# Moving the stream B mask transposes to the end of the preceding B pass, and placing the stream A exponentials after the transposed-block copies

A Trainium2 kernel in raw Bass, reviewed for correctness before it was run.

## The reference

~~~python
import numpy as np
import jax
import jax.numpy as jnp
def _softmax(x, axis=-1):
    return jax.nn.softmax(x, axis=axis)
def _gelu(x):
    return jax.nn.gelu(x, approximate=True)
def _silu(x):
    return jax.nn.silu(x)
def _sigmoid(x):
    return jax.nn.sigmoid(x)
def _layernorm(x, axis=-1, eps=1e-05):
    m = jnp.mean(x, axis=axis, keepdims=True)
    v = jnp.var(x, axis=axis, keepdims=True)
    return (x - m) / jnp.sqrt(v + eps)
def _scatter_add(tgt, idx, src, axis=0):
    return tgt.at[idx].add(src)
def _segment_sum(src, seg, n):
    return jax.ops.segment_sum(src, seg, n)
kernel_name = 'mk_adj_preln_d4_adj_r2_9c8d6e'
def setup_inputs(seed: int=0):
    np.random.seed(seed)
    _w = jnp.asarray
    def _rec_inputs():
        import jax
        import jax.numpy as jnp
        _gk = jax.random.key(seed)
        x = -0.0002928 + 1 * jax.random.normal(jax.random.fold_in(_gk, 1), (16, 512, 256), jnp.float32)
        _w = (1.0 + jnp.arange(512, dtype=jnp.float32)) ** (-0.5)
        _w = _w / _w.mean()
        _pij = jnp.clip(0.00390625 * _w[:, None] * _w[None, :], 0.0, 1.0)
        _a = jax.random.uniform(jax.random.fold_in(_gk, 2), (16, 512, 512)) < _pij
        _a = jnp.logical_or(_a, jnp.eye(512, dtype=bool))
        adj = _a.astype(jnp.int32)
        return (x, adj)
    x, adj = _rec_inputs()
    def _L0_gnn_setup():
        import jax, jax.numpy as jnp
        import numpy as np
        B, N, D = (8, 512, 256)
        NH = 8
        DK = D // NH
        key = jax.random.key(seed)
        ks = jax.random.split(key, 6)
        x = jax.random.normal(ks[0], (B, N, D), dtype=jnp.float32)
        adj = jax.random.randint(ks[1], (B, N, N), 0, 2, dtype=jnp.int32)
        adj = jnp.maximum(adj, jnp.eye(N, dtype=jnp.int32)[None])
        s = 1.0 / np.sqrt(D)
        Wq = jax.random.normal(ks[2], (D, D), dtype=jnp.float32) * s
        Wk = jax.random.normal(ks[3], (D, D), dtype=jnp.float32) * s
        Wv = jax.random.normal(ks[4], (D, D), dtype=jnp.float32) * s
        Wo = jax.random.normal(ks[5], (D, D), dtype=jnp.float32) * s
        return {'x': x, 'adj': adj, 'Wq': Wq, 'Wk': Wk, 'Wv': Wv, 'Wo': Wo}
    _L0_gnn_all = _L0_gnn_setup()
    _L0_gnn_in = {k: v for k, v in _L0_gnn_all.items() if k in ('Wq', 'Wk', 'Wv', 'Wo')}
    del _L0_gnn_all
    def _L1_gnn_setup():
        import jax, jax.numpy as jnp
        import numpy as np
        B, N, DIN, DOUT = (8, 1024, 256, 256)
        key = jax.random.key(seed)
        kx, ka, kw, kb, kattn = jax.random.split(key, 5)
        x = jax.random.normal(kx, (B, N, DIN), dtype=jnp.float32)
        adjacency_matrix = jax.random.randint(ka, (B, N, N), 0, 2, dtype=jnp.int32)
        lim_w = float(np.sqrt(1.0 / DIN))
        W = jax.random.uniform(kw, (DOUT, DIN), minval=-lim_w, maxval=lim_w, dtype=jnp.float32)
        b = jax.random.uniform(kb, (DOUT,), minval=-lim_w, maxval=lim_w, dtype=jnp.float32)
        lim_a = float(np.sqrt(6.0 / (DOUT + DOUT)))
        attn = jax.random.uniform(kattn, (DOUT, DOUT), minval=-lim_a, maxval=lim_a, dtype=jnp.float32)
        return {'x': x, 'adjacency_matrix': adjacency_matrix, 'W': W, 'b': b, 'attn': attn}
    _L1_gnn_all = _L1_gnn_setup()
    _L1_gnn_in = {k: v for k, v in _L1_gnn_all.items() if k in ('W', 'b', 'attn')}
    del _L1_gnn_all
    def _L2_gnn_setup():
        import jax, jax.numpy as jnp
        import numpy as np
        B, N, IN_DIM, OUT_DIM, H = (512, 128, 256, 256, 8)
        D = OUT_DIM // H
        key = jax.random.key(seed)
        k1, k2, k3, k4 = jax.random.split(key, 4)
        x = jax.random.normal(k1, (B, N, IN_DIM), dtype=jnp.float32)
        adj = jax.random.randint(k2, (B, N, N), 0, 2, dtype=jnp.int32)
        W = jax.random.normal(k3, (IN_DIM, OUT_DIM), dtype=jnp.float32) / np.sqrt(IN_DIM).astype(np.float32)
        a = jax.random.normal(k4, (H, 2 * D), dtype=jnp.float32) * 0.1
        return {'x': x, 'adj': adj, 'W': W, 'a': a}
    _L2_gnn_all = _L2_gnn_setup()
    _L2_gnn_in = {k: v for k, v in _L2_gnn_all.items() if k in ('W', 'a')}
    del _L2_gnn_all
    def _L3_gnn_setup():
        import jax, jax.numpy as jnp
        import numpy as np
        ALPHA = 0.2
        def _leaky(x):
            return jnp.where(x >= 0, x, ALPHA * x)
        key = jax.random.key(seed)
        k1, k2, k3, k4 = jax.random.split(key, 4)
        B, N, F_in, F_out = (4, 1024, 256, 256)
        h = jax.random.normal(k1, (B, N, F_in), dtype=jnp.float32)
        W = jax.random.normal(k2, (F_in, F_out), dtype=jnp.float32) * 0.05
        a = jax.random.normal(k3, (2 * F_out, 1), dtype=jnp.float32) * 0.05
        adj = jax.random.randint(k4, (B, N, N), 0, 2, dtype=jnp.int32)
        return {'h': h, 'W': W, 'a': a, 'adj': adj}
    _L3_gnn_all = _L3_gnn_setup()
    _L3_gnn_in = {k: v for k, v in _L3_gnn_all.items() if k in ('W', 'a')}
    del _L3_gnn_all
    return {'x': x, 'adj': adj, 'L0_gnn_Wq': _L0_gnn_in['Wq'], 'L0_gnn_Wk': _L0_gnn_in['Wk'], 'L0_gnn_Wv': _L0_gnn_in['Wv'], 'L0_gnn_Wo': _L0_gnn_in['Wo'], 'L1_gnn_W': _L1_gnn_in['W'], 'L1_gnn_b': _L1_gnn_in['b'], 'L1_gnn_attn': _L1_gnn_in['attn'], 'L2_gnn_W': _L2_gnn_in['W'], 'L2_gnn_a': _L2_gnn_in['a'], 'L3_gnn_W': _L3_gnn_in['W'], 'L3_gnn_a': _L3_gnn_in['a']}
def reference(x, adj, L0_gnn_Wq, L0_gnn_Wk, L0_gnn_Wv, L0_gnn_Wo, L1_gnn_W, L1_gnn_b, L1_gnn_attn, L2_gnn_W, L2_gnn_a, L3_gnn_W, L3_gnn_a):
    import jax
    import jax.numpy as jnp
    def _L0_gnn_ref(x, adj, Wq, Wk, Wv, Wo):
        import jax, jax.numpy as jnp
        import numpy as np
        B, N, D = (8, 512, 256)
        NH = 8
        DK = D // NH
        b, n, d = x.shape
        sqrt_dk = jnp.asarray(np.sqrt(DK), dtype=x.dtype)
        def heads(t):
            return t.reshape(b, n, NH, DK).transpose(0, 2, 1, 3)
        q = heads(x @ Wq)
        k = heads(x @ Wk)
        v = heads(x @ Wv)
        scores = jnp.einsum('bhnd,bhmd->bhnm', q, k) / sqrt_dk
        mask = adj.astype(bool)[:, None]
        scores = jnp.where(mask, scores, -jnp.inf)
        attn = jax.nn.softmax(scores, axis=-1)
        out = jnp.einsum('bhnm,bhmd->bhnd', attn, v)
        out = out.transpose(0, 2, 1, 3).reshape(b, n, d)
        return jax.nn.relu(out) @ Wo
    def _L1_gnn_ref(x, adjacency_matrix, W, b, attn):
        import jax, jax.numpy as jnp
        import numpy as np
        B, N, DIN, DOUT = (8, 1024, 256, 256)
        h = jnp.einsum('bni,oi->bno', x, W) + b
        ha = jnp.einsum('bmi,ij->bmj', h, attn)
        scores = jnp.einsum('bmj,bnj->bmn', ha, h)
        scores = jnp.where(adjacency_matrix == 0, -jnp.inf, scores)
        attn_weights = jax.nn.softmax(scores, axis=-1)
        x_out = jnp.einsum('bmn,bnd->bmd', attn_weights, h)
        return jax.nn.elu(x_out)
    def _L2_gnn_ref(x, adj, W, a):
        import jax, jax.numpy as jnp
        import numpy as np
        B, N, IN_DIM, OUT_DIM, H = (512, 128, 256, 256, 8)
        D = OUT_DIM // H
        b, n, _ = x.shape
        h = (x @ W).reshape(b, n, H, D)
        a1, a2 = (a[:, :D], a[:, D:])
        s_i = jnp.einsum('bnhd,hd->bnh', h, a1)
        s_j = jnp.einsum('bnhd,hd->bnh', h, a2)
        e = s_i[:, :, None, :] + s_j[:, None, :, :]
        e = jax.nn.leaky_relu(e, negative_slope=0.2)
        mask = (adj != 0)[..., None]
        e = jnp.where(mask, e, -jnp.inf)
        alpha = jax.nn.softmax(e, axis=2)
        alpha = jnp.nan_to_num(alpha, nan=0.0)
        out = jnp.einsum('bijh,bjhd->bihd', alpha, h).reshape(b, n, OUT_DIM)
        return jax.nn.elu(out)
    def _L3_gnn_ref(h, W, a, adj):
        import jax, jax.numpy as jnp
        import numpy as np
        ALPHA = 0.2
        def _leaky(x):
            return jnp.where(x >= 0, x, ALPHA * x)
        F_out = W.shape[1]
        Wh = jnp.matmul(h, W)
        Wh_sg = jax.lax.stop_gradient(Wh)
        a1 = a[:F_out, 0]
        a2 = a[F_out:, 0]
        s_i = Wh_sg @ a1
        s_j = Wh_sg @ a2
        e = _leaky(s_i[:, :, None] + s_j[:, None, :])
        e = jnp.where(adj > 0, e, jnp.float32(-9000000000000000.0))
        attention = jax.nn.softmax(e, axis=1)
        h_prime = jnp.einsum('bij,bjf->bif', attention, Wh)
        return _leaky(h_prime)
    h = jnp.maximum(_layernorm(x, axis=-1), 0.0)
    x = x + _L0_gnn_ref(h, adj, L0_gnn_Wq, L0_gnn_Wk, L0_gnn_Wv, L0_gnn_Wo)
    h = jnp.maximum(_layernorm(x, axis=-1), 0.0)
    x = x + _L1_gnn_ref(h, adj, L1_gnn_W, L1_gnn_b, L1_gnn_attn)
    h = jnp.maximum(_layernorm(x, axis=-1), 0.0)
    x = x + _L2_gnn_ref(h, adj, L2_gnn_W, L2_gnn_a)
    h = jnp.maximum(_layernorm(x, axis=-1), 0.0)
    x = x + _L3_gnn_ref(h, L3_gnn_W, L3_gnn_a, adj)
    return x
_drawn_inputs = setup_inputs
def setup_inputs(seed=0):
    import zlib
    import numpy as np
    out = dict(_drawn_inputs(seed))
    spreads = {}
    factors = {}
    for name, (base, spread) in spreads.items():
        noise = np.random.default_rng([zlib.crc32(name.encode()), seed]).standard_normal(out[name].shape)
        drawn = base * np.exp(spread * noise) if base else spread * noise
        out[name] = jnp.asarray(drawn.astype(out[name].dtype))
    for name, factor in factors.items():
        out[name] = (out[name] * factor).astype(out[name].dtype)
    return out
~~~

## The kernel before

This version passed the check below.

Parts that the change does not touch are left out, as marked.

~~~python
import math
from contextlib import ExitStack
import numpy as np
import concourse.bass as bass
from concourse import mybir
F32 = mybir.dt.float32
F32R = mybir.dt.float32r
BF16 = mybir.dt.bfloat16
I32 = mybir.dt.int32
ALU = mybir.AluOpType
ACT = mybir.ActivationFunctionType
AX = mybir.AxisListType
P = 128
BATCH = 16
N = 512
D = 256
H = 8
DK = D // H
NT = N // P
C = D // P
G = P // DK
MASKED = 1e30
EPS = 1e-5
SLOPE = 0.2
L0_BLOCKS = H * NT
BLOCKS = L0_BLOCKS + NT
STACK = 16 * 4 * G
CONSTS = 11
QK_AFTER = 4
STACKING = 16.0
LAG = 3
OUT_AFTER = 3
RING = 4
MATRICES = ["Wq", "Wk", "Wv", "Wo", "W1T", "M1", "W2", "W3"]
class Signal:
    def __init__(self, sem, per):
        self.sem, self.per = sem, per
    def at(self, b, k):
        return b * self.per + k
def later(b, n):
    return not isinstance(b, int) or b >= n
class Stream:
    pass
def interleave(first, second):
    streams = [list(first), list(second)]
    left = [sum(work + wait for *_, work, wait in s) for s in streams]
# ... lines 47 to 56 left out
def steps_a(last=False):
    yield ("A", "turn_norm", 0, 1.0, 2.3)
    for j in range(2):
        yield ("A", "qk", j, 1.3, 0)
    yield ("A", "v", 0, 2.6, STACKING)
    for k in range(L0_BLOCKS + LAG):
        if k < L0_BLOCKS:
            yield ("A", "score0", k, 0.22, 0)
        if k == QK_AFTER - 1:
            for j in range(2, 2 * C):
                yield ("A", "qk", j, 1.3, 0)
        if k >= LAG:
            yield ("A", "turn", k - LAG, 0.5, 0.4)
            if (k - LAG) % G == 0 and k > LAG:
                yield ("A", "pv0", (k - LAG) // G - 1, 0.9, 0)
            if (k - LAG) == G * NT:
                yield ("A", "copy0", 0, 0, 0.3)
            if k - LAG == G * NT + OUT_AFTER - 1:
                yield ("A", "out0", 0, 0.5, 0)
    yield ("A", "pv0", C * NT - 1, 0.9, 0)
    yield ("A", "copy0", C - 1, 0, 0.8)
    yield ("A", "out0", C - 1, 0.47, 1.5)
    yield ("A", "turn_out", 0, 1.0, 2.3)
    yield ("A", "wo", 0, 2.6, 1.3)
    if not last:
        yield ("A", "load_next", 0, 0, 0)
    yield ("A", "stats", 1, 0, 4.0)
    yield ("A", "turn_norm", 1, 1.0, 2.3)
    yield ("A", "h1", 0, 2.6, 1.3)
    for j in range(C):
        yield ("A", "proj1", j, 1.3, 0)
    if not last:
        yield ("A", "stats_next", 0, 0, 1.0)
    for m in range(NT + LAG):
        if m < NT:
            yield ("A", "score1", m, 1.3, 0)
        if m >= LAG:
            yield ("A", "turn", L0_BLOCKS + m - LAG, 0.47, 0.2)
    yield ("A", "pv1", 0, 6.9, 3.5)
    yield ("A", "elu1", 0, 0, 0)
def steps_b():
    yield ("B", "masks", 0, 1.6, 0)
    yield ("B", "stats", 0, 0, 4.0)
    yield ("B", "turn_norm", 0, 1.0, 2.3)
    yield ("B", "sums2", 0, 1.3, 0)
    yield ("B", "v2", 0, 2.6, 1.5)
    yield ("B", "factors", 0, 0.5, 1.5)
    for g in range(G):
        yield ("B", "spread", g, 0.22, 0.3)
    for g in range(G):
        yield ("B", "weights2", g, 0, 0.66)
    for u in range(1, C * NT + 1):
        if u == NT:
            for g in range(G):
# ... lines 111 to 114 left out
                    yield ("B", "weights2", G * u + 2 * half + g, 0, 0.2)
            yield ("B", "pv2", 2 * (u - 1) + half, 0.95, 0)
        if u % NT == 0:
            yield ("B", "copy2", u // NT - 1, 0, 1.2)
            yield ("B", "out2", u // NT - 1, 1, 0 if u == NT else 2.5)
    yield ("B", "elu2", 0, 0, 4.0)
    yield ("B", "stats", 1, 0, 4.0)
    yield ("B", "turn_norm", 1, 1.0, 2.3)
    yield ("B", "sums3", 0, 2.6, 0)
    yield ("B", "v3", 0, 2.6, 1.5)
    for j in range(NT):
        yield ("B", "edges3", j, 0, 1.5)
    yield ("B", "pv3", 0, 7, 2)
    yield ("B", "store", 0, 0, 0)
def build(nc, x, adj, Wq, Wk, Wv, Wo, W1, b1, attn, W2, a2, W3, a3, out):
    x_dram = x.rearrange("b (t p) d -> b p t d", p=P)
    adj_dram = adj.rearrange("b (t p) m -> b p t m", p=P)
    out_dram = out.rearrange("b (t p) d -> b p t d", p=P)
    ctx = ExitStack()
    with ctx:
        def sb(name, shape, dt=F32):
            return ctx.enter_context(nc.sbuf_tensor(name, shape, dt))
        def signal(name, per=1):
            return Signal(ctx.enter_context(nc.semaphore(name)), per)
        ident = sb("ident", [P, P])
        ident_bf = sb("ident_bf", [P, P], BF16)
        pick = sb("pick", [2 * DK, H, P], F32R)
        halves = sb("halves", [P, NT])
# ... lines 143 to 154 left out
        adj_in = sb("adj_in", [P, NT // 2, N], I32)
        mask = [sb(f"mask{s}", [P, NT, N], BF16) for s in range(2)]
        x_mid = [sb(f"x_mid{s}", [P, NT, D]) for s in range(2)]
        A, B = Stream(), Stream()
        for S, name in ((A, "A"), (B, "B")):
# ... lines 160 to 170 left out
            S.pair = ctx.enter_context(nc.psum_tensor(f"{name}_pair", [P, 2 * N], F32))
            S.bank = [ctx.enter_context(nc.psum_tensor(f"{name}_bank{i}", [P, N], F32)) for i in range(2)]
# ... lines 173 to 293 left out
        def batches(engine, steps):
            def run(order, b, s):
                for stream, name, k in order:
                    if (stream, name) not in steps:
                        continue
                    if name.endswith("_next"):
                        steps[stream, name](b + 1, 1 - s, k)
                    elif stream == "A":
                        steps[stream, name](b, s, k)
                    else:
                        steps[stream, name](b - 1, 1 - s, k)
            run([("A", "load_next", 0), ("A", "stats_next", 0)], -1, 1)
            run(interleave(steps_a(), []), 0, 0)
            run(interleave(steps_a(), steps_b()), 1, 1)
            with engine.Fori(1, BATCH // 2 - 1) as i:
                run(interleave(steps_a(), steps_b()), 2 * i, 0)
                run(interleave(steps_a(), steps_b()), 2 * i + 1, 1)
            run(interleave(steps_a(), steps_b()), BATCH - 2, 0)
            run(interleave(steps_a(last=True), steps_b()), BATCH - 1, 1)
            run(interleave([], steps_b()), BATCH, 0)
        dve_passed = ctx.enter_context(nc.semaphore("dve_passed"))
        pool_passed = ctx.enter_context(nc.semaphore("pool_passed"))
        block = ctx.enter_context(nc.Block())
        @block.sync
        def _(sp):
            for i, w in enumerate([Wq, Wk, Wv, Wo, W1, attn, W2, W3]):
                sp.dma_start(raw[:, i, :, :], w.rearrange("(c p) d -> p c d", p=P)).then_inc(weights_in.sem, 16)
            sp.dma_start(t1_bias[:, :], b1.rearrange("(c p) -> p c", p=P), allow_slow_non_contiguous=True
                         ).then_inc(weights_in.sem, 16)
            sp.dma_start(b1_row[:, :], b1.rearrange("(o d) -> o d", o=1).broadcast_to([P, D])).then_inc(weights_in.sem, 16)
            sp.dma_start(raw2[:, 0:2 * D], a2.rearrange("h d -> (h d)").rearrange("(o d) -> o d", o=1).broadcast_to([P, 2 * D])).then_inc(weights_in.sem, 16)
            sp.dma_start(raw2[:, 2 * D:4 * D], a3.rearrange("d o -> o d").broadcast_to([P, 2 * D])).then_inc(weights_in.sem, 16)
            def load(b, s, k):
                if later(b, 1):
                    sp.wait_ge(res0.sem, res0.at(b, 0))
                sp.dma_start(x_in[:, :, :], x_dram[b]).then_inc(x_loaded.sem, 16)
                for half in range(2):
                    if later(b, 1) or half:
                        sp.wait_ge(mask_ready.sem, mask_ready.at(b, half))
                    sp.dma_start(adj_in[:, :, :], adj_dram[b, :, half * 2:half * 2 + 2, :]).then_inc(adj_loaded.sem, 16)
            def stack(b, s, j):
# ... lines 335 to 337 left out
                if j == 0:
                    if later(b, 1):
                        sp.wait_ge(scored.sem, scored.at(b - 1, BLOCKS))
                sp.wait_ge(qk_hi_ok.sem, qk_hi_ok.at(b, j + 1))
# ... lines 342 to 348 left out
        def _(pool):
# ... lines 350 to 362 left out
            pool.affine_select(out=pick_f, in_=pick_f, compare_op=ALU.not_equal, fill=1.0,
                               base=-DK, pattern=[[-1, H], [0, P]], channel_multiplier=1).then_inc(consts.sem, 1)
            pool.tensor_copy(ident_bf[:, :], ident[:, :]).then_inc(consts.sem, 1)
            def load(b, s, k):
                if later(b, 2):
                    pool.wait_ge(mT_psum.sem, mT_psum.at(b - 2, NT))
                for half in range(2):
                    pool.wait_ge(adj_loaded.sem, adj_loaded.at(b, 16 * (half + 1)))
                    pool.sem_inc(pool_passed)
                    pool.tensor_scalar(mask[s][:, half * 2:half * 2 + 2, :], adj_in[:, :, :], -1.0, -MASKED,
                                       ALU.add, ALU.mult).then_inc(mask_ready.sem, 1)
            def rstd(S):
                def stats(b, s, k):
                    pool.wait_ge(S.eps_in.sem, S.eps_in.at(b, k + 1))
                    pool.tensor_tensor(S.rstd[:, :], S.vareps[:, :], halves[:, :], ALU.pow).then_inc(S.rstd_ok.sem, 1)
# ... lines 378 to 386 left out
            batches(pool, {("A", "load_next"): load, ("A", "stats_next"): rstd(A), ("A", "stats"): rstd(A),
                           ("B", "stats"): rstd(B),
                           ("B", "elu2"): edge_mask, ("B", "store"): store})
            pool.wait_ge(stored.sem, stored.at(BATCH - 1, 16))
        @block.tensor
        def _(pe):
            def three(psum, lhs, rhs, first=True, last=True):
                n = len(lhs)
                for c in range(n):
# ... lines 396 to 430 left out
            pe.wait_ge(ready.sem, 1)
            def turn_norm(S, b, k):
                for c in range(C):
                    for t in range(NT):
# ... lines 435 to 440 left out
            def values(S, b, wh, wl):
# ... lines 442 to 444 left out
                return mm
            def turn_norm_a(b, s, k):
                pe.wait_ge(A.normed.sem, A.normed.at(b, k + 1))
                if k == 0:
                    if later(b, 1):
                        pe.wait_ge(y1_ok.sem, y1_ok.at(b - 1, 1))
                turn_norm(A, b, k)
            def qk(b, s, j):
                if j == 0:
                    halves_in(A, b, 1)
# ... lines 455 to 460 left out
            def v(b, s, k):
                pe.wait_ge(qk_hi_ok.sem, qk_hi_ok.at(b, 2))
                pe.wait_ge(qk_lo_ok.sem, qk_lo_ok.at(b, 2))
                values(A, b, w_hi["Wv"], w_lo["Wv"]).then_inc(A.v_psum.sem, 1)
            def score0(b, s, k):
                c, t, g = k // (G * NT), k // G % NT, k % G
                h = G * c + g
# ... lines 468 to 477 left out
                pe.matmul(bank, q_stack[:, h, t * P:(t + 1) * P], k_stack[:, h, :],
                          start=True, stop=True).then_inc(scored.sem, 1)
            def turn(b, s, k):
                pe.wait_ge(exps.sem, exps.at(b, k + 1))
                if k > 0:
# ... lines 483 to 504 left out
            def out0(b, s, c):
                blocks = G * NT * (c + 1) + (OUT_AFTER if c == 0 else 0)
                pe.wait_ge(kept.sem, kept.at(b, blocks))
                pe.wait_ge(A.oT_ok.sem, A.oT_ok.at(b, c + 1))
                turn_back(A.bank[0], A.oT).then_inc(A.o_psum.sem, 1)
            def turn_out(b, s, k):
                pe.wait_ge(A.o_ok.sem, A.o_ok.at(b, C))
                turn_norm(A, b, 1)
            def wo(b, s, k):
                halves_in(A, b, 2)
                values(A, b, w_hi["Wo"], w_lo["Wo"]).then_inc(wo_psum.sem, 1)
            def h1(b, s, k):
                halves_in(A, b, 3)
                values(A, b, w_hi["W1T"], w_lo["W1T"]).then_inc(h1_psum.sem, 1)
            def proj1(b, s, c):
                if c == 0:
                    pe.wait_ge(h1_ok.sem, h1_ok.at(b, 1))
                three(A.pair[:, c * N:(c + 1) * N], cols(w_hi["M1"], w_lo["M1"], c * P, (c + 1) * P),
                      cols(A.hT_hi, A.hT_lo, 0, N)).then_inc(p1_psum.sem, 1)
            def score1(b, s, m):
                if m == 0:
                    pe.wait_ge(p1_hi_ok.sem, p1_hi_ok.at(b, C))
                    pe.wait_ge(p1_lo_ok.sem, p1_lo_ok.at(b, C))
                if m >= 2:
                    pe.wait_ge(masked.sem, masked.at(b, L0_BLOCKS + m - 1))
                three(A.pair[:, (m % 2) * N:(m % 2 + 1) * N], cols(t1_hi, t1_lo, m * P, (m + 1) * P),
                      cols(A.hT_hi, A.hT_lo, 0, N)).then_inc(scored.sem, 1)
            def rows_product(S, weights, value):
                for i in range(NT):
                    for j in range(NT):
                        mm = pe.matmul(S.pair[:, i * D:(i + 1) * D], weights(i, j),
                                       value[:, j, :], start=j == 0, stop=j == NT - 1)
                return mm
            def pv1(b, s, k):
                pe.wait_ge(kept.sem, kept.at(b, BLOCKS))
                rows_product(A, lambda i, j: A.probsT[:, i, j * P:(j + 1) * P], A.val).then_inc(o1_psum.sem, 1)
            def masks(b, s, k):
                for m in range(NT):
                    bank = B.bank[m % 2][:, :].bitcast(BF16)
                    if m >= 2:
                        pe.wait_ge(adjT_ok.sem, adjT_ok.at(b, m - 1))
                    if m == 0:
                        pe.wait_ge(mask_ready.sem, mask_ready.at(b, 2))
                    for t in range(NT):
                        mm = pe.transpose(bank[:, t * P:(t + 1) * P], mask[s][:, t, m * P:(m + 1) * P], ident_bf[:, :])
                    mm.then_inc(mT_psum.sem, 1)
            def turn_norm_b(b, s, k):
                pe.wait_ge(B.normed.sem, B.normed.at(b, k + 1))
                if k == 0:
                    if later(b, 1):
                        pe.wait_ge(y3_ok.sem, y3_ok.at(b - 1, 1))
                turn_norm(B, b, k)
            def sums2(b, s, k):
                halves_in(B, b, 1)
                pe.wait_ge(adjT_ok.sem, adjT_ok.at(b, NT))
                three(B.bank[0][:, :], cols(wa2_hi, wa2_lo, 0, P), cols(B.hT_hi, B.hT_lo, 0, N)).then_inc(s2_psum.sem, 1)
            def v2(b, s, k):
                values(B, b, w_hi["W2"], w_lo["W2"]).then_inc(B.v_psum.sem, 1)
            def factors(b, s, k):
                pe.wait_ge(rgf_ok.sem, rgf_ok.at(b, 1))
                for t in range(NT):
                    mm = pe.transpose(B.bank[1][:, t * 3 * DK:(t + 1) * 3 * DK], rgf[:, t * P:(t + 1) * P],
                                      ident[0:3 * DK, 0:3 * DK])
                mm.then_inc(gf_psum.sem, 1)
            def spread(b, s, h):
# ... lines 570 to 574 left out
                pe.matmul(B.pair[:, (h % 2) * N:(h % 2 + 1) * N], pick[:, h, :], r_split[:, :],
                          start=True, stop=True).then_inc(r_psum.sem, 1)
            def pv2(b, s, k):
                u, dens = k // 2, k % 2
                c, j = u // NT, u % NT
                if not dens:
                    pe.wait_ge(w2_ok.sem, w2_ok.at(b, u + 1))
                    if u == 0:
# ... lines 583 to 585 left out
                for g in range(G):
                    h = G * c + g
                    stationary = gf[:, j, DK + h:DK + h + 1].broadcast_to([P, DK]) if dens else \
                        B.val[:, j, h * DK:(h + 1) * DK]
                    mm = pe.matmul(B.bank[dens][DK * g:DK * (g + 1), :], stationary,
                                   B.probsT[:, u % 2 * G + g, :], start=j == 0, stop=j == NT - 1)
                if dens:
# ... lines 593 to 601 left out
            def sums3(b, s, k):
                halves_in(B, b, 2)
                three(B.bank[0][:, :], cols(wi3_hi, wi3_lo, 0, P), cols(B.hT_hi, B.hT_lo, 0, N))
                for t in range(NT):
                    mm = three(B.bank[1][:, 2 * t:2 * t + 2], cols(B.hT_hi, B.hT_lo, t * P, (t + 1) * P),
                               cols(wj3_hi, wj3_lo, 0, 2))
                mm.then_inc(s3_psum.sem, 1)
            def v3(b, s, k):
                values(B, b, w_hi["W3"], w_lo["W3"]).then_inc(v3_psum.sem, 1)
            def pv3(b, s, k):
                pe.wait_ge(att3.sem, att3.at(b, NT))
                pe.wait_ge(val3_ok.sem, val3_ok.at(b, 1))
                rows_product(B, lambda i, j: B.probsT[:, j, i * P:(i + 1) * P], B.val).then_inc(o3_psum.sem, 1)
            batches(pe, {("A", "turn_norm"): turn_norm_a, ("A", "turn_out"): turn_out, ("A", "qk"): qk, ("A", "v"): v, ("A", "score0"): score0,
                         ("A", "turn"): turn, ("A", "pv0"): pv0, ("A", "out0"): out0, ("A", "wo"): wo, ("A", "h1"): h1,
                         ("A", "proj1"): proj1, ("A", "score1"): score1, ("A", "pv1"): pv1,
                         ("B", "masks"): masks, ("B", "turn_norm"): turn_norm_b, ("B", "sums2"): sums2,
                         ("B", "v2"): v2, ("B", "factors"): factors, ("B", "spread"): spread,
                         ("B", "pv2"): pv2, ("B", "out2"): out2, ("B", "sums3"): sums3, ("B", "v3"): v3, ("B", "pv3"): pv3})
        @block.scalar
        def _(act):
            def upper(S, b, k):
                act.wait_ge(S.hT_psum.sem, S.hT_psum.at(b, k))
                act.activation(S.hT_hi[:, :, :].rearrange("p c n -> p (c n)"), S.pair[:, :], ACT.Relu).then_inc(S.hT_hi_ok.sem, 1)
            def turn_norm_a(b, s, k):
                upper(A, b, 1 + 2 * k)
            def qk(b, s, j):
                which = j % 2
                if later(b, 1) or j // 2:
                    act.wait_ge(stacked[which].sem, stacked[which].at(b, STACK * (j // 2)))
                act.wait_ge(qk_psum.sem, qk_psum.at(b, j + 1))
                act.activation(qk_hi[:, which, :], A.pair[:, which * N:(which + 1) * N], ACT.Copy).then_inc(qk_hi_ok.sem, 1)
            def v(b, s, k):
                act.wait_ge(A.v_psum.sem, A.v_psum.at(b, 1))
                act.activation(A.val[:, :, :].rearrange("p t d -> p (t d)"), A.pair[:, :], ACT.Copy).then_inc(A.v_ok.sem, 1)
            def exp_block(b, k):
                act.wait_ge(masked.sem, masked.at(b, k + 1))
                act.activation(probs[:, k % RING, :], probs[:, k % RING, :], ACT.Exp, scale=-1.0,
                               bias=neg_max[:, k:k + 1], accum_out=den[:, k:k + 1]).then_inc(exps.sem, 1)
            def score0(b, s, k):
                exp_block(b, k)
            def score1(b, s, m):
                exp_block(b, L0_BLOCKS + m)
            def turn(b, s, k):
                slot = k % (2 * G)
                act.wait_ge(turned.sem, turned.at(b, k + 1))
                act.activation(A.probsT[:, slot, :], A.bank[0][:, :], ACT.Copy).then_inc(kept.sem, 1)
            def copy0(b, s, c):
                act.wait_ge(A.pv.sem, A.pv.at(b, c + 1))
                act.activation(A.oT[:, :], A.bank[1][:, :], ACT.Copy).then_inc(A.oT_ok.sem, 1)
            def turn_out(b, s, k):
                upper(A, b, 2)
            def proj1(b, s, c):
                act.wait_ge(p1_psum.sem, p1_psum.at(b, c + 1))
                act.activation(t1_hi[:, c, :], A.pair[:, c * N:(c + 1) * N], ACT.Identity,
                               bias=t1_bias[:, c:c + 1]).then_inc(p1_hi_ok.sem, 1)
            def exp_clipped(S):
                def step(b, s, k):
                    act.wait_ge(S.clip.sem, S.clip.at(b, 1))
                    act.activation(S.e[:, :, :], S.e[:, :, :], ACT.Exp).then_inc(S.exped.sem, 1)
                return step
            def turn_norm_b(b, s, k):
                upper(B, b, 1 + k)
            def factors(b, s, k):
                act.wait_ge(cbias_ok.sem, cbias_ok.at(b, 1))
                act.activation(rgf[:, :], B.bank[0][0:3 * DK, :], ACT.Exp, scale=coef[0:3 * DK, :],
                               bias=cbias[0:3 * DK, :]).then_inc(rgf_ok.sem, 1)
                act.wait_ge(gf_psum.sem, gf_psum.at(b, 1))
                act.activation(gf[:, :, :], B.bank[1][:, 0:NT * 3 * DK].rearrange("p (t r) -> p t r", t=NT)[:, :, DK:3 * DK],
                               ACT.Copy).then_inc(gf_ok.sem, 1)
            def spread(b, s, h):
# ... lines 673 to 676 left out
            def copy2(b, s, c):
                act.wait_ge(w2_used.sem, w2_used.at(b, NT * (c + 1)))
                act.activation(B.oT[:, :], B.bank[0][:, :], ACT.Copy)
                act.activation(dT[:, :], B.bank[1][:, :], ACT.Copy).then_inc(B.oT_ok.sem, 1)
            def sum_edges(j):
                act.activation(B.probsT[:, G + j % 2, :], B.bank[0][:, :], ACT.Identity,
                               bias=sj3[:, 2 * j:2 * j + 1]).then_inc(u3.sem, 1)
            def sums3(b, s, k):
                act.wait_ge(s3_psum.sem, s3_psum.at(b, 1))
                act.activation(sj3[:, :], B.bank[1][:, 0:NT * 2], ACT.Copy).then_inc(sj3_ok.sem, 1)
                act.wait_ge(sj3_ok.sem, sj3_ok.at(b, 1))
                for j in range(2):
# ... lines 689 to 692 left out
            def edges3(b, s, j):
                if j + 2 < NT:
                    act.wait_ge(leaky3.sem, leaky3.at(b, j + 1))
                    sum_edges(j + 2)
                act.wait_ge(neg3_ok.sem, neg3_ok.at(b, j + 1))
                act.activation(B.probsT[:, j, :], B.probsT[:, G + 2 + j % 2, :], ACT.Exp, scale=-1.0, bias=neg3[:, j:j + 1],
                               accum_out=den3[:, j:j + 1]).then_inc(att3.sem, 1)
            def pv3(b, s, k):
                act.wait_ge(o3_psum.sem, o3_psum.at(b, 1))
                act.activation(B.y[:, :, :].rearrange("p t d -> p (t d)"), B.pair[:, :], ACT.Copy).then_inc(y3_ok.sem, 1)
            act.wait_ge(consts.sem, CONSTS)
            act.wait_ge(attn_turned.sem, 1)
            act.activation(attn_t.rearrange("p c d -> p (c d)"), B.pair[:, 0:C * D], ACT.Copy).then_inc(attnT_ok.sem, 1)
            act.wait_ge(aw_psum.sem, 1)
            act.activation(aw.rearrange("p c d -> p (c d)"), B.pair[:, 0:C * D], ACT.Copy).then_inc(aw_ok.sem, 1)
            act.wait_ge(ready.sem, 1)
            batches(act, {("A", "turn_norm"): turn_norm_a, ("A", "qk"): qk, ("A", "v"): v, ("A", "score0"): score0,
                          ("A", "turn"): turn, ("A", "copy0"): copy0, ("A", "turn_out"): turn_out,
                          ("A", "proj1"): proj1, ("A", "score1"): score1, ("A", "elu1"): exp_clipped(A),
                          ("B", "turn_norm"): turn_norm_b, ("B", "factors"): factors,
                          ("B", "spread"): spread, ("B", "copy2"): copy2, ("B", "elu2"): exp_clipped(B),
                          ("B", "sums3"): sums3, ("B", "v3"): v3, ("B", "edges3"): edges3, ("B", "pv3"): pv3})
        @block.vector
        def _(dve):
            steps_done = [0]
            def link(ins):
                steps_done[0] += 1
                ins.then_inc(set_v.sem, 1)
                dve.wait_ge(set_v.sem, steps_done[0])
            def split(hi, lo, value):
                link(dve.tensor_copy(hi, value))
# ... lines 724 to 735 left out
            for part, dst in ((0, wi3), (1, wj3)):
                for c in range(C):
                    link(dve.tensor_tensor(prod[:, c, :], w3_raw[:, c, :], a3_bc[:, part, :], ALU.mult))
                    link(dve.tensor_reduce(out=cmax[:, :], in_=prod[:, c, :], axis=AX.X, op=ALU.add, negate=True))
                    link(dve.tensor_copy(dst[:, c, :], cmax[:, :].broadcast_to([P, dst.shape[2]])))
            link(dve.tensor_scalar(raw[:, 0, :, :], raw[:, 0, :, :], -1.0 / math.sqrt(DK), None, ALU.mult))
            dve.wait_ge(m1_psum.sem, 1)
            link(dve.tensor_copy(raw[:, 4, :, :].rearrange("p c d -> p (c d)"), A.pair[:, 0:C * D]))
# ... lines 744 to 750 left out
            def normalise(S, b, k, x):
                for t in range(NT):
                    last = dve.bn_stats(out=S.stats[:, t, :], in_=x[:, t, :])
                last.then_inc(S.stat.sem, 1)
                dve.wait_ge(S.stat.sem, S.stat.at(b, k + 1))
                dve.sem_inc(dve_passed)
                for t in range(NT):
                    last = dve.bn_aggr(out=S.meanvar[:, t, :], in_=S.stats[:, t, :])
                last.then_inc(S.aggr.sem, 1)
                dve.wait_ge(S.aggr.sem, S.aggr.at(b, k + 1))
                dve.tensor_scalar(S.vareps[:, :], S.meanvar[:, :, 1], EPS, None, ALU.add).then_inc(S.eps_in.sem, 1)
                dve.wait_ge(S.rstd_ok.sem, S.rstd_ok.at(b, k + 1))
                for t in range(NT):
                    last = dve.tensor_scalar(S.xn[:, t, :], x[:, t, :], S.meanvar[:, t, 0:1], S.rstd[:, t:t + 1],
                                             ALU.subtract, ALU.mult)
                last.then_inc(S.normed.sem, 1)
            def lower(S, b, k):
                dve.wait_ge(S.hT_hi_ok.sem, S.hT_hi_ok.at(b, k))
# ... lines 769 to 771 left out
            def stats_a(b, s, k):
# ... lines 773 to 777 left out
                else:
                    dve.wait_ge(res0.sem, res0.at(b, 1))
                    normalise(A, b, 1, x_mid[s])
            def turn_norm_a(b, s, k):
                lower(A, b, 1 + 2 * k)
            def qk(b, s, j):
                which = j % 2
                dve.wait_ge(qk_hi_ok.sem, qk_hi_ok.at(b, j + 1))
# ... lines 786 to 788 left out
            def mask_block(b, s, k):
# ... lines 790 to 794 left out
                dve.tensor_tensor_reduce(out=probs[:, k % RING, :], in0=A.pair[:, (k % 2) * N:(k % 2 + 1) * N],
                                         in1=mask[s][:, t, :], scale=1.0, scalar=3e38, op0=ALU.add,
                                         op1=ALU.min, accum_out=neg_max[:, k:k + 1]).then_inc(masked.sem, 1)
            def score0(b, s, k):
                if k == 0:
                    dve.wait_ge(mask_ready.sem, mask_ready.at(b, 2))
                mask_block(b, s, k)
            def score1(b, s, m):
                mask_block(b, s, L0_BLOCKS + m)
            def out0(b, s, c):
# ... lines 805 to 821 left out
            def h1(b, s, k):
                dve.wait_ge(h1_psum.sem, h1_psum.at(b, 1))
                dve.tensor_tensor(A.val[:, :, :], A.pair[:, :].rearrange("p (t d) -> p t d", t=NT),
                                  b1_row[:, :].rearrange("p (o d) -> p o d", o=1).broadcast_to([P, NT, D]),
                                  ALU.add).then_inc(h1_ok.sem, 1)
            def proj1(b, s, c):
                dve.wait_ge(p1_hi_ok.sem, p1_hi_ok.at(b, c + 1))
                dve.scalar_tensor_tensor(out=t1_lo[:, c, :], in0=A.pair[:, c * N:(c + 1) * N],
                                         scalar=t1_bias[:, c:c + 1], in1=t1_hi[:, c, :].bitcast(F32),
                                         op0=ALU.add, op1=ALU.subtract).then_inc(p1_lo_ok.sem, 1)
            def elu_add(S, b, s):
                dve.tensor_scalar(S.e[:, :, :], S.y[:, :, :], 0.0, None, ALU.min).then_inc(S.clip.sem, 1)
                dve.wait_ge(S.exped.sem, S.exped.at(b, 1))
                dve.scalar_tensor_tensor(out=S.y[:, :, :], in0=S.e[:, :, :], scalar=-1.0, in1=S.y[:, :, :],
                                         op0=ALU.add, op1=ALU.max).then_inc(S.elu.sem, 1)
                dve.wait_ge(S.elu.sem, S.elu.at(b, 1))
                dve.tensor_tensor(x_mid[s][:, :, :], x_mid[s][:, :, :], S.y[:, :, :], ALU.add).then_inc(S.x_ok.sem, 1)
            def pv1(b, s, k):
                dve.wait_ge(o1_psum.sem, o1_psum.at(b, 1))
                dve.reciprocal(rden[:, L0_BLOCKS:BLOCKS], den[:, L0_BLOCKS:BLOCKS]).then_inc(rd1.sem, 1)
                dve.wait_ge(rd1.sem, rd1.at(b, 1))
                dve.tensor_tensor(A.y[:, :, :], A.pair[:, :].rearrange("p (t d) -> p t d", t=NT),
                                  rden[:, L0_BLOCKS:BLOCKS].rearrange("p (t o) -> p t o", o=1).broadcast_to([P, NT, D]),
                                  ALU.mult).then_inc(y1_ok.sem, 1)
            def elu1(b, s, k):
                dve.wait_ge(y1_ok.sem, y1_ok.at(b, 1))
                elu_add(A, b, s)
            def masks(b, s, k):
                for m in range(NT):
                    dve.wait_ge(mT_psum.sem, mT_psum.at(b, m + 1))
                    dve.tensor_scalar(adjT[:, m, :], B.bank[m % 2][:, :].bitcast(BF16)[:, 0:N], 1.0, None,
                                      ALU.is_le).then_inc(adjT_ok.sem, 1)
            def stats_b(b, s, k):
                dve.wait_ge((A if k == 0 else B).x_ok.sem, (A if k == 0 else B).x_ok.at(b, 1))
                normalise(B, b, k, x_mid[s])
            def turn_norm_b(b, s, k):
                lower(B, b, 1 + k)
            def sums2(b, s, k):
                dve.wait_ge(s2_psum.sem, s2_psum.at(b, 1))
                dve.tensor_reduce(out=cmax[0:3 * DK, :], in_=B.bank[0][0:3 * DK, :], axis=AX.X,
                                  op=ALU.max, negate=True).then_inc(cmax_part.sem, 1)
                dve.wait_ge(cmax_part.sem, cmax_part.at(b, 1))
                dve.tensor_scalar(cmax[0:DK, :], cmax[DK:2 * DK, :], -1.0, None, ALU.mult).then_inc(cmax_part.sem, 1)
                dve.wait_ge(cmax_part.sem, cmax_part.at(b, 2))
                dve.tensor_tensor(cbias[0:3 * DK, :], cmax[0:3 * DK, :], coef[0:3 * DK, :], ALU.mult).then_inc(cbias_ok.sem, 1)
            def factors(b, s, k):
                dve.wait_ge(rgf_ok.sem, rgf_ok.at(b, 1))
                dve.tensor_scalar(r_split[0:DK, :], rgf[0:DK, :], 1.0, None, ALU.min).then_inc(r_hi.sem, 1)
                dve.wait_ge(r_hi.sem, r_hi.at(b, 1))
                dve.scalar_tensor_tensor(out=r_split[DK:2 * DK, :], in0=rgf[0:DK, :], scalar=1.0,
# ... lines 872 to 880 left out
            def weights2(b, s, k):
# ... lines 882 to 891 left out
                if g == G - 1:
                    last.then_inc(w2_ok.sem, 1)
            def out2(b, s, c):
                dve.wait_ge(B.o_psum.sem, B.o_psum.at(b, c + 1))
# ... lines 896 to 906 left out
            def edges3(b, s, j):
                dve.wait_ge(u3.sem, u3.at(b, j + 1))
                if j == 0:
                    dve.wait_ge(maskT_ok.sem, maskT_ok.at(b, 1))
# ... lines 911 to 917 left out
                dve.tensor_tensor_reduce(out=row, in0=row, in1=maskT[:, j, :],
                                         scale=1.0, scalar=3e38, op0=ALU.add, op1=ALU.min,
                                         accum_out=neg3[:, j:j + 1]).then_inc(neg3_ok.sem, 1)
            def pv3(b, s, k):
                dve.wait_ge(att3.sem, att3.at(b, NT))
# ... lines 923 to 925 left out
                for j in range(NT):
                    last = dve.tensor_scalar(B.val[:, j, :], B.val[:, j, :], rden3[:, j:j + 1], None, ALU.mult)
                last.then_inc(val3_ok.sem, 1)
                dve.wait_ge(y3_ok.sem, y3_ok.at(b, 1))
                dve.scalar_tensor_tensor(out=B.xn[:, :, :], in0=B.y[:, :, :], scalar=SLOPE, in1=B.y[:, :, :],
                                         op0=ALU.mult, op1=ALU.max).then_inc(leaky_out.sem, 1)
                dve.wait_ge(leaky_out.sem, leaky_out.at(b, 1))
                dve.tensor_tensor(x_mid[s][:, :, :], x_mid[s][:, :, :], B.xn[:, :, :], ALU.add).then_inc(final_ok.sem, 1)
            batches(dve, {("A", "stats_next"): stats_a, ("A", "stats"): stats_a, ("A", "turn_norm"): turn_norm_a,
                          ("A", "qk"): qk, ("A", "score0"): score0, ("A", "out0"): out0,
                          ("A", "turn_out"): turn_out, ("A", "wo"): wo, ("A", "h1"): h1, ("A", "proj1"): proj1,
                          ("A", "score1"): score1, ("A", "pv1"): pv1, ("A", "elu1"): elu1,
                          ("B", "masks"): masks, ("B", "stats"): stats_b, ("B", "turn_norm"): turn_norm_b,
                          ("B", "sums2"): sums2, ("B", "factors"): factors, ("B", "weights2"): weights2,
                          ("B", "out2"): out2, ("B", "elu2"): elu2, ("B", "edges3"): edges3, ("B", "pv3"): pv3})
_INS = ["x", "adj", "L0_gnn_Wq", "L0_gnn_Wk", "L0_gnn_Wv", "L0_gnn_Wo", "L1_gnn_W", "L1_gnn_b", "L1_gnn_attn",
        "L2_gnn_W", "L2_gnn_a", "L3_gnn_W", "L3_gnn_a"]
def kernel(**inputs):
    import numpy as _np
    import concourse.bacc as _bacc
    from concourse import mybir as _mybir
    from concourse.bass_utils import run_bass_kernel_spmd as _run
    nc = _bacc.Bacc("TRN2", target_bir_lowering=False, num_devices=1)
    arrays, args = {}, []
    for name in _INS:
        a = _np.ascontiguousarray(inputs[name])
        arrays[f"in_{name}"] = a
        args.append(nc.dram_tensor(f"in_{name}", a.shape, _mybir.dt.from_np(a.dtype), kind="ExternalInput").ap())
    args.append(nc.dram_tensor("out_x", (BATCH, N, D), F32, kind="ExternalOutput").ap())
# ... lines 955 to 958 left out
~~~

## The change

The change shortens the start of each stream B pass by transposing the next batch's adjacency mask late in the current pass, one `masks_next` step per 128-column block, next to the layer 3 product. A short prologue run supplies the first batch, and `steps_b(last=True)` omits the step in the final pass. On the scalar engine, each stream A exponential becomes its own `exp` step, issued one block late and after the copy of an older transposed block, so that the engine waits less on the vector engine. New waits on `u3` and `neg3_ok` protect the PSUM banks and `adjT`, which the previous batch's layer 3 still uses.

~~~diff
--- before.py
+++ after.py
@@ -66,8 +66,11 @@
             for j in range(2, 2 * C):
                 yield ("A", "qk", j, 1.3, 0)
         if k >= LAG:
             yield ("A", "turn", k - LAG, 0.5, 0.4)
+        if 1 <= k <= L0_BLOCKS:
+            yield ("A", "exp", k - 1, 0, 0)
+        if k >= LAG:
             if (k - LAG) % G == 0 and k > LAG:
                 yield ("A", "pv0", (k - LAG) // G - 1, 0.9, 0)
             if (k - LAG) == G * NT:
                 yield ("A", "copy0", 0, 0, 0.3)
@@ -90,13 +93,14 @@
     for m in range(NT + LAG):
         if m < NT:
             yield ("A", "score1", m, 1.3, 0)
         if m >= LAG:
-            yield ("A", "turn", L0_BLOCKS + m - LAG, 0.47, 0.2)
+            yield ("A", "turn", L0_BLOCKS + m - LAG, 0.5, 0.4)
+        if 1 <= m <= NT:
+            yield ("A", "exp", L0_BLOCKS + m - 1, 0, 0)
     yield ("A", "pv1", 0, 6.9, 3.5)
     yield ("A", "elu1", 0, 0, 0)
-def steps_b():
-    yield ("B", "masks", 0, 1.6, 0)
+def steps_b(last=False):
     yield ("B", "stats", 0, 0, 4.0)
     yield ("B", "turn_norm", 0, 1.0, 2.3)
     yield ("B", "sums2", 0, 1.3, 0)
     yield ("B", "v2", 0, 2.6, 1.5)
@@ -123,8 +127,11 @@
     yield ("B", "sums3", 0, 2.6, 0)
     yield ("B", "v3", 0, 2.6, 1.5)
     for j in range(NT):
         yield ("B", "edges3", j, 0, 1.5)
+    if not last:
+        for m in range(NT):
+            yield ("B", "masks_next", m, 0.4, 0)
     yield ("B", "pv3", 0, 7, 2)
     yield ("B", "store", 0, 0, 0)
 def build(nc, x, adj, Wq, Wk, Wv, Wo, W1, b1, attn, W2, a2, W3, a3, out):
     x_dram = x.rearrange("b (t p) d -> b p t d", p=P)
@@ -303,15 +310,16 @@
                     else:
                         steps[stream, name](b - 1, 1 - s, k)
             run([("A", "load_next", 0), ("A", "stats_next", 0)], -1, 1)
             run(interleave(steps_a(), []), 0, 0)
+            run([("B", "masks_next", m) for m in range(NT)], 0, 0)
             run(interleave(steps_a(), steps_b()), 1, 1)
             with engine.Fori(1, BATCH // 2 - 1) as i:
                 run(interleave(steps_a(), steps_b()), 2 * i, 0)
                 run(interleave(steps_a(), steps_b()), 2 * i + 1, 1)
             run(interleave(steps_a(), steps_b()), BATCH - 2, 0)
             run(interleave(steps_a(last=True), steps_b()), BATCH - 1, 1)
-            run(interleave([], steps_b()), BATCH, 0)
+            run(interleave([], steps_b(last=True)), BATCH, 0)
         dve_passed = ctx.enter_context(nc.semaphore("dve_passed"))
         pool_passed = ctx.enter_context(nc.semaphore("pool_passed"))
         block = ctx.enter_context(nc.Block())
         @block.sync
@@ -537,18 +545,19 @@
                 return mm
             def pv1(b, s, k):
                 pe.wait_ge(kept.sem, kept.at(b, BLOCKS))
                 rows_product(A, lambda i, j: A.probsT[:, i, j * P:(j + 1) * P], A.val).then_inc(o1_psum.sem, 1)
-            def masks(b, s, k):
-                for m in range(NT):
-                    bank = B.bank[m % 2][:, :].bitcast(BF16)
-                    if m >= 2:
-                        pe.wait_ge(adjT_ok.sem, adjT_ok.at(b, m - 1))
-                    if m == 0:
-                        pe.wait_ge(mask_ready.sem, mask_ready.at(b, 2))
-                    for t in range(NT):
-                        mm = pe.transpose(bank[:, t * P:(t + 1) * P], mask[s][:, t, m * P:(m + 1) * P], ident_bf[:, :])
-                    mm.then_inc(mT_psum.sem, 1)
+            def masks(b, s, m):
+                bank = B.bank[m % 2][:, :].bitcast(BF16)
+                if m == 0:
+                    pe.wait_ge(mask_ready.sem, mask_ready.at(b, 2))
+                    if later(b, 1):
+                        pe.wait_ge(u3.sem, u3.at(b - 1, NT))
+                if m >= 2:
+                    pe.wait_ge(adjT_ok.sem, adjT_ok.at(b, m - 1))
+                for t in range(NT):
+                    mm = pe.transpose(bank[:, t * P:(t + 1) * P], mask[s][:, t, m * P:(m + 1) * P], ident_bf[:, :])
+                mm.then_inc(mT_psum.sem, 1)
             def turn_norm_b(b, s, k):
                 pe.wait_ge(B.normed.sem, B.normed.at(b, k + 1))
                 if k == 0:
                     if later(b, 1):
@@ -614,9 +623,9 @@
                 rows_product(B, lambda i, j: B.probsT[:, j, i * P:(i + 1) * P], B.val).then_inc(o3_psum.sem, 1)
             batches(pe, {("A", "turn_norm"): turn_norm_a, ("A", "turn_out"): turn_out, ("A", "qk"): qk, ("A", "v"): v, ("A", "score0"): score0,
                          ("A", "turn"): turn, ("A", "pv0"): pv0, ("A", "out0"): out0, ("A", "wo"): wo, ("A", "h1"): h1,
                          ("A", "proj1"): proj1, ("A", "score1"): score1, ("A", "pv1"): pv1,
-                         ("B", "masks"): masks, ("B", "turn_norm"): turn_norm_b, ("B", "sums2"): sums2,
+                         ("B", "masks_next"): masks, ("B", "turn_norm"): turn_norm_b, ("B", "sums2"): sums2,
                          ("B", "v2"): v2, ("B", "factors"): factors, ("B", "spread"): spread,
                          ("B", "pv2"): pv2, ("B", "out2"): out2, ("B", "sums3"): sums3, ("B", "v3"): v3, ("B", "pv3"): pv3})
         @block.scalar
         def _(act):
@@ -633,16 +642,12 @@
                 act.activation(qk_hi[:, which, :], A.pair[:, which * N:(which + 1) * N], ACT.Copy).then_inc(qk_hi_ok.sem, 1)
             def v(b, s, k):
                 act.wait_ge(A.v_psum.sem, A.v_psum.at(b, 1))
                 act.activation(A.val[:, :, :].rearrange("p t d -> p (t d)"), A.pair[:, :], ACT.Copy).then_inc(A.v_ok.sem, 1)
-            def exp_block(b, k):
+            def exp(b, s, k):
                 act.wait_ge(masked.sem, masked.at(b, k + 1))
                 act.activation(probs[:, k % RING, :], probs[:, k % RING, :], ACT.Exp, scale=-1.0,
                                bias=neg_max[:, k:k + 1], accum_out=den[:, k:k + 1]).then_inc(exps.sem, 1)
-            def score0(b, s, k):
-                exp_block(b, k)
-            def score1(b, s, m):
-                exp_block(b, L0_BLOCKS + m)
             def turn(b, s, k):
                 slot = k % (2 * G)
                 act.wait_ge(turned.sem, turned.at(b, k + 1))
                 act.activation(A.probsT[:, slot, :], A.bank[0][:, :], ACT.Copy).then_inc(kept.sem, 1)
@@ -705,11 +710,11 @@
             act.activation(attn_t.rearrange("p c d -> p (c d)"), B.pair[:, 0:C * D], ACT.Copy).then_inc(attnT_ok.sem, 1)
             act.wait_ge(aw_psum.sem, 1)
             act.activation(aw.rearrange("p c d -> p (c d)"), B.pair[:, 0:C * D], ACT.Copy).then_inc(aw_ok.sem, 1)
             act.wait_ge(ready.sem, 1)
-            batches(act, {("A", "turn_norm"): turn_norm_a, ("A", "qk"): qk, ("A", "v"): v, ("A", "score0"): score0,
+            batches(act, {("A", "turn_norm"): turn_norm_a, ("A", "qk"): qk, ("A", "v"): v, ("A", "exp"): exp,
                           ("A", "turn"): turn, ("A", "copy0"): copy0, ("A", "turn_out"): turn_out,
-                          ("A", "proj1"): proj1, ("A", "score1"): score1, ("A", "elu1"): exp_clipped(A),
+                          ("A", "proj1"): proj1, ("A", "elu1"): exp_clipped(A),
                           ("B", "turn_norm"): turn_norm_b, ("B", "factors"): factors,
                           ("B", "spread"): spread, ("B", "copy2"): copy2, ("B", "elu2"): exp_clipped(B),
                           ("B", "sums3"): sums3, ("B", "v3"): v3, ("B", "edges3"): edges3, ("B", "pv3"): pv3})
         @block.vector
@@ -845,13 +850,14 @@
                                   ALU.mult).then_inc(y1_ok.sem, 1)
             def elu1(b, s, k):
                 dve.wait_ge(y1_ok.sem, y1_ok.at(b, 1))
                 elu_add(A, b, s)
-            def masks(b, s, k):
-                for m in range(NT):
-                    dve.wait_ge(mT_psum.sem, mT_psum.at(b, m + 1))
-                    dve.tensor_scalar(adjT[:, m, :], B.bank[m % 2][:, :].bitcast(BF16)[:, 0:N], 1.0, None,
-                                      ALU.is_le).then_inc(adjT_ok.sem, 1)
+            def masks(b, s, m):
+                dve.wait_ge(mT_psum.sem, mT_psum.at(b, m + 1))
+                if m == 0 and later(b, 1):
+                    dve.wait_ge(neg3_ok.sem, neg3_ok.at(b - 1, NT))
+                dve.tensor_scalar(adjT[:, m, :], B.bank[m % 2][:, :].bitcast(BF16)[:, 0:N], 1.0, None,
+                                  ALU.is_le).then_inc(adjT_ok.sem, 1)
             def stats_b(b, s, k):
                 dve.wait_ge((A if k == 0 else B).x_ok.sem, (A if k == 0 else B).x_ok.at(b, 1))
                 normalise(B, b, k, x_mid[s])
             def turn_norm_b(b, s, k):
@@ -934,9 +940,9 @@
             batches(dve, {("A", "stats_next"): stats_a, ("A", "stats"): stats_a, ("A", "turn_norm"): turn_norm_a,
                           ("A", "qk"): qk, ("A", "score0"): score0, ("A", "out0"): out0,
                           ("A", "turn_out"): turn_out, ("A", "wo"): wo, ("A", "h1"): h1, ("A", "proj1"): proj1,
                           ("A", "score1"): score1, ("A", "pv1"): pv1, ("A", "elu1"): elu1,
-                          ("B", "masks"): masks, ("B", "stats"): stats_b, ("B", "turn_norm"): turn_norm_b,
+                          ("B", "masks_next"): masks, ("B", "stats"): stats_b, ("B", "turn_norm"): turn_norm_b,
                           ("B", "sums2"): sums2, ("B", "factors"): factors, ("B", "weights2"): weights2,
                           ("B", "out2"): out2, ("B", "elu2"): elu2, ("B", "edges3"): edges3, ("B", "pv3"): pv3})
 _INS = ["x", "adj", "L0_gnn_Wq", "L0_gnn_Wk", "L0_gnn_Wv", "L0_gnn_Wo", "L1_gnn_W", "L1_gnn_b", "L1_gnn_attn",
         "L2_gnn_W", "L2_gnn_a", "L3_gnn_W", "L3_gnn_a"]
~~~

## The check

The check is the build for the chip, then a run in the instruction-level simulator with its race detector on. The run must end, and the outputs must be finite and agree with the reference within bounds. The ways it can end:

A. it passes
B. a data race: two accesses to the same memory (SBUF, PSUM or DRAM) that nothing orders, a PSUM bank conflict among them
C. a semaphore race: a wait that different increments can meet, or an increment or clear that is not ordered with a wait and can change what the wait sees
D. deadlock or hang: instructions wait on each other for ever, whether the build finds the cycle, the simulator stops, or the run times out
E. NaN or inf turns up in an output or on the way
F. wrong values: finite, but they differ from the reference by more than the check allows
G. a read of memory that was never written or still holds another tile's data, or an access out of bounds
H. the build refuses the kernel: no space, an operand or instruction that the hardware rules do not allow, or a check of the builder such as low-precision accumulation
I. the chip stops the program with an error

## The review, before the run

**Batch arguments of the new step (least trust).** `masks_next` ends in `_next`, so the unchanged dispatcher in `run` takes its first branch: `steps[stream, name](b + 1, 1 - s, k)`. That branch was written for stream A, whose current batch is `b`. Stream B works on `b - 1` with slot `1 - s`, so its next batch is `b` with slot `s`. No hunk touches this branch, and `masks` uses `b` and `s` as given.

The prologue `run([("B", "masks_next", m) for m in range(NT)], 0, 0)` should transpose batch 0 from `mask[0]`. It calls `masks(1, 1, m)` instead.

- PE, m = 0: `mask_ready.at(1, 2)` is 4. Pool reaches it, because `load_next` for batch 1 ran inside A's batch 0 and `later(1, 2)` is false.
- PE then evaluates `later(1, 1)`, which is true, and executes `pe.wait_ge(u3.sem, u3.at(0, NT))`, that is u3 ≥ 4. Only ACT's `sum_edges` increments `u3`, first in B's `sums3` for batch 0. ACT waits there for `s3_psum`, which PE raises in `sums3` of `run(..., 1, 1)`, after the prologue in PE's own stream. PE therefore waits on work that lies behind it.
- DVE, m = 0: it waits for `mT_psum.at(1, 1)`. With four increments per batch that is 5, and the count is 0. Without the `u3` wait, the four prologue transposes would still raise it only to 4. DVE would also face `neg3_ok.at(0, NT)`, which it raises itself later, in `edges3`.

ACT and Pool have no `masks_next` entry. They run on into batch 1 and stop for lack of PE and DVE results. Nothing breaks the cycle.

**Later trips under the same numbering.** `run(..., 1, 1)` would request batch 2 from slot 0 and the pass at `BATCH - 1` would request batch 16, which does not exist. Batch 0 would never be transposed. The `mask[s]` reuse guard on Pool, `mT_psum.at(b - 2, NT)`, would be off by a batch as well. None of this is reached.

**The protection, with the intended arguments (b, s).** `u3` ≥ NT for the previous batch orders ACT's last read of `B.bank[0]` before the transposes, and the `sj3` copy from `B.bank[1]` precedes it in ACT. `neg3_ok` covers the last layer 3 step on DVE before `adjT` is overwritten. From m = 2, `adjT_ok.at(b, m - 1)` guards reuse of each bank. The design is sound; the batch number is not.

**The exponential move.**
- Counts: `1 <= k <= L0_BLOCKS` gives exp 0..31, and `1 <= m <= NT` gives 32..35, so there are 36 per batch and each occurs once.
- Progress: PE's `turn(j)` sits at iteration j + 3, and exp(j) at j + 1 on ACT, so every `exps` wait is met by an earlier iteration. Before exp(k - 1), ACT waits for `turned` of block k - 3, which needs exp(k - 3), already issued.
- Ring: block k reuses the slot of block k - 4. PE turns that block at iteration k - 1, and the turn needs its exp, so the delayed exp is not overtaken.
- `den` and `neg_max` use one column per block. `kept` for a block still implies its exp, so `out0` and `pv1` remain ordered.

**Other points.** Shapes, dtypes, banks and operand forms of the transposes and of the `is_le` compare are unchanged. A step name missing from an engine's table is skipped, so nothing fails while the program is assembled. No new unordered access appears in A's batch 0, which runs before the stall.

Chances: A 3%, B 2%, C 1%, D 91%, E 0.5%, F 1%, G 0.5%, H 1%, I 0%.

Forecast: D

## The result

The version deadlocked.

~~~text
DeadlockException: Deadlock detected!
simulate(): machine quiescent with 39 timeline(s) still parked — deadlock:
  core 0 I-1478: parked on DeviceAcquire { device: Engine { engine: PE, component: WAIT_STAGE }, role: OTHER, parts: DeviceParts { mask: 65535, mode: 0 } }
  core 0 I-1478: parked on SemWait { wait: SyncWait { sync_type: semaphore, id: 191, ant_name: Some("u3"), wait_mode: sem_ge_imm, wait_value: Some(4), wait_reg: None }, receive_overhead_ns: 29 }
  core 0 I-1479: parked on DeviceAcquire { device: Engine { engine: PE, component: WAIT_STAGE }, role: OTHER, parts: DeviceParts { mask: 65535, mode: 0 } }
  core 0 I-1480: parked on DeviceAcquire { device: Engine { engine: PE, component: WAIT_STAGE }, role: OTHER, parts: DeviceParts { mask: 65535, mode: 0 } }
  core 0 I-1481: parked on DeviceAcquire { device: Engine { engine: PE, component: WAIT_STAGE }, role: OTHER, parts: DeviceParts { mask: 65535, mode: 0 } }
  core 0 I-1482: parked on DeviceAcquire { device: Engine { engine: PE, component: WAIT_STAGE }, role: OTHER, parts: DeviceParts { mask: 65535, mode: 0 } }
  core 0 I-1483: parked on DeviceAcquire { device: Engine { engine: PE, component: WAIT_STAGE }, role: OTHER, parts: DeviceParts { mask: 65535, mode: 0 } }
  core 0 I-1484: parked on DeviceAcquire { device: Engine { engine: PE, component: WAIT_STAGE }, role: OTHER, parts: DeviceParts { mask: 65535, mode: 0 } }
  core 0 I-1485: parked on DeviceAcquire { device: Engine { engine: PE, component: WAIT_STAGE }, role: OTHER, parts: DeviceParts { mask: 65535, mode: 0 } }
  core 0 I-148: parked on SemWait { wait: SyncWait { sync_type: semaphore, id: 155, ant_name: Some("qk_hi_ok"), wait_mode: sem_ge_imm, wait_value: Some(5), wait_reg: None }, receive_overhead_ns: 0 }
  core 0 I-1495: parked on DeviceAcquire { device: Engine { engine: PE, component: WAIT_STAGE }, role: OTHER, parts: DeviceParts { mask: 65535, mode: 0 }
~~~

## The repair

A later version passed the same check. Against the failing version:

~~~diff
--- before.py
+++ after.py
@@ -297,24 +297,20 @@
         aw = probs[:, 1, :].rearrange("p (c d) -> p c d", c=C)
         attn_t = probs[:, 0, :].rearrange("p (c d) -> p c d", c=C)
         pick_f = raw2[0:2 * DK, 3072:3072 + H * P].rearrange("p (h m) -> p h m", h=H)
         n_raw = len(MATRICES)
         def batches(engine, steps):
             def run(order, b, s):
                 for stream, name, k in order:
                     if (stream, name) not in steps:
                         continue
-                    if name.endswith("_next"):
-                        steps[stream, name](b + 1, 1 - s, k)
-                    elif stream == "A":
-                        steps[stream, name](b, s, k)
-                    else:
-                        steps[stream, name](b - 1, 1 - s, k)
+                    ahead = (stream == "A") + name.endswith("_next")
+                    steps[stream, name](b - 1 + ahead, s if ahead == 1 else 1 - s, k)
             run([("A", "load_next", 0), ("A", "stats_next", 0)], -1, 1)
             run(interleave(steps_a(), []), 0, 0)
             run([("B", "masks_next", m) for m in range(NT)], 0, 0)
             run(interleave(steps_a(), steps_b()), 1, 1)
             with engine.Fori(1, BATCH // 2 - 1) as i:
                 run(interleave(steps_a(), steps_b()), 2 * i, 0)
                 run(interleave(steps_a(), steps_b()), 2 * i + 1, 1)
             run(interleave(steps_a(), steps_b()), BATCH - 2, 0)
             run(interleave(steps_a(last=True), steps_b()), BATCH - 1, 1)
~~~

## Why

**The fault.** The dispatcter in `run` chooses the batch and slot of a step from its name. For every name that ends in `_next` the failing version executes `steps[stream, name](b + 1, 1 - s, k)`. That suits stream A, whose current batch is `b`. Stream B works on `b - 1` in slot `1 - s`, so its next batch is `b` in slot `s`. The new step `("B", "masks_next", m)` takes stream A's numbers and is one batch too far ahead, in the other slot.

**Order of events on PE.**
1. After A's batch 0, PE reaches `run([("B", "masks_next", m) for m in range(NT)], 0, 0)`, which calls `masks(1, 1, 0)`.
2. The wait `mask_ready.at(b, 2)` comes first in the code. PE got past it, since the tool shows the later wait.
3. `later(1, 1)` is true, so PE waits for `u3.at(0, NT)`, which is 0 * per + 4 = 4. The tool prints this: "u3", wait_value 4, on PE.
4. After this in PE's stream comes `run(interleave(steps_a(), steps_b()), 1, 1)`, which holds PE's `sums3` and its increment of `s3_psum`.

The holder is ACT. It raises `u3` only in `sum_edges`, called from `sums3` and `edges3`. The first such call in ACT's stream is in that same run, and follows a wait on `s3_psum`. PE thus waits on ACT, and ACT's increment needs a PE instruction that stands behind the wait. The other PE timelines, parked on `WAIT_STAGE`, queue behind it.

The `qk_hi_ok` wait for 5 agrees. With the four `qk` steps per batch, 5 is the first of batch 1. PE never produces that product, so it stopped before batch 1's `qk`, hence in the prologue. The value 4 for `u3` alone would not settle this, because the intended call `masks(1, 1, 0)` in the following run asks for 4 too. There `sums3` and `edges3` come earlier, so the wait can be met.

DVE is caught separately by the code. Its prologue step waits for `mT_psum.at(1, 1)`, 5 at four increments per batch, while PE has made no prologue transpose.

**The repair.** It changes only the dispatch, with `ahead = (stream == "A") + name.endswith("_next")` and one call. The four cases become:

| Step | ahead | batch, slot |
|---|---|---|
| B, current | 0 | `b - 1`, `1 - s` |
| B, `_next` | 1 | `b`, `s` |
| A, current | 1 | `b`, `s` |
| A, `_next` | 2 | `b + 1`, `1 - s` |

Only the B `_next` row differs from before. The prologue now calls `masks(0, 0, m)`: `later(0, 1)` is false, and neither `u3` nor `neg3_ok` is waited on. DVE waits for `mT_psum.at(0, 1)`. The runs with `b` from 1 to 15 transpose batches 1 to 15, so each batch is done once from its own slot. This cures the numbering and keeps every new wait. The repair leaves the moved exponentials, the split of `masks` and the waits on `u3` and `neg3_ok` as they were, and the later version passed with them; the `u3` wait on which PE stopped was wrong through the batch number it was given.

**Not settled.** Eleven lines are printed of 39 parked timelines, and DVE's is not identifiable among them. The `per` values stand in lines left out, so 5 for `mT_psum` and the batch of the `qk_hi_ok` wait rest on counting increments. Dropping only the `u3` wait would, by the code, still leave DVE's wait unmet: not run.

## On a chip

A chip would hang too, since the wait needs an increment that stands behind it in the same dependency chain. This rests on the code and on the Trainium skill's page on debugging hangs, which lists unsatisfiable semaphore waits among the usual causes of a kernel hang and describes the run ending in an execution timeout; no chip run is shown.

## The review in hindsight

The review was right, and the deciding step was to follow the new name through unchanged code: "No hunk touches this branch, and `masks` uses `b` and `s` as given." From that it worked out `masks(1, 1, m)` and the wait for u3 ≥ 4, which the tool printed. It also put the wait and the PE step that ACT needs in PE's own order, which is what makes the wait a deadlock and not a delay.

One side remark is wrong. It says "Without the `u3` wait, the four prologue transposes would still raise it only to 4." With `b` equal to 1, PE's own line `pe.wait_ge(adjT_ok.sem, adjT_ok.at(b, m - 1))` would stop it at m = 2, since DVE has compared nothing. Only two of the four steps, of four transposes and one increment each, would be issued and `mT_psum` would stand at 2. The conclusion that DVE's wait stays unmet is unchanged.

## What to carry to other kernels

When a new step joins a dispatcher that derives its arguments from a name or a stream, evaluate the dispatcher for that step with numbers, above all when its branch was written for another stream with a different batch offset. Then take the first call, usually the prologue, and check each wait's value against what can have been raised by that point in every engine's code order. A guard such as `later(b, 1)` did not remove the first-trip wait here, because batch number 1 reached it in place of 0.
